# A change to a kernel

A Trainium2 kernel in raw Bass. Each change is traced through the code before it is run; then its result is given, and at the end why.

## The inputs

From the reference program:

~~~python
kernel_name = 'mk_sandwich_d2_jaxref_r8_6951f2'
~~~

The reference program's inputs, by name, type and shape:

~~~text
L0_attn_x: float32 [16, 512, 128]
L0_attn_A: float32 [128]
L0_attn_B: float32 [128, 128]
L0_attn_W: float32 [128, 128]
L0_attn_b: float32 [128]
L0_ffn_n1_w: float32 [128]
L0_ffn_n2_w: float32 [128]
L0_ffn_wq: float32 [128, 128]
L0_ffn_wk: float32 [128, 128]
L0_ffn_wv: float32 [128, 128]
L0_ffn_wo: float32 [128, 128]
L0_ffn_qn_w: float32 [8]
L0_ffn_kn_w: float32 [8]
L0_ffn_gate_w: float32 [4, 128]
L0_ffn_e0_up: float32 [256, 128]
L0_ffn_e0_down: float32 [128, 256]
L0_ffn_e1_w1: float32 [256, 128]
L0_ffn_e1_w2: float32 [256, 128]
L0_ffn_e1_down: float32 [128, 256]
L0_ffn_e2_l1: float32 [256, 128]
L0_ffn_e2_l2: float32 [256, 256]
L0_ffn_e2_l3: float32 [256, 256]
L0_ffn_e2_l4: float32 [128, 256]
L0_ffn_e3_down: float32 [128, 128]
L0_ffn_e3_up: float32 [256, 128]
L0_ffn_e3_out: float32 [128, 256]
L1_attn_Wa_w: float32 [32, 128]
L1_attn_Wa_b: float32 [32]
L1_attn_log_gamma: float32 []
L1_attn_WB_w: float32 [32, 128]
L1_attn_WB_b: float32 [32]
L1_attn_WC_w: float32 [128, 32]
L1_attn_WC_b: float32 [128]
L1_attn_D_skip: float32 [128]
L1_attn_ln_w: float32 [128]
L1_attn_ln_b: float32 [128]
L1_ffn_w_gate: int32 [384, 128]
L1_ffn_w_up: int32 [384, 128]
L1_ffn_w_down: int32 [128, 384]
~~~

## The kernel

This version passes the check below. Parts that the changes do not touch are left out, as marked.

~~~python
import math
from contextlib import ExitStack
import numpy as np
import concourse.bass as bass
from concourse import mybir
F32 = mybir.dt.float32
BF16 = mybir.dt.bfloat16
I32 = mybir.dt.int32
ALU = mybir.AluOpType
ACT = mybir.ActivationFunctionType
AX = mybir.AxisListType
P = 128
B, T, D = 16, 512, 128
NT = T // P
TILES = B * NT
LN_EPS = 1e-5
RMS_EPS = 1.1920929e-07
HEADS, HD = 16, 8
PAIRS = HEADS // 2
GROUP = 4
MASKED = 32
WIDE = D - MASKED
STATE = 32
# ... lines 24 to 35 left out
def constant_table():
# ... lines 37 to 45 left out
    turn = 2 * np.pi * ((n * f) % STATE) / STATE
    alt = (-1.0) ** np.arange(STATE)
    re, im = np.cos(turn), -np.sin(turn)
# ... lines 49 to 62 left out
    put("earlier", np.tile((e[None, :] < e[:, None]).astype(float).reshape(1, 16), (P, 1)))
    return c.astype(np.float32)
def pipeline(eng, depth, *stages, unroll=2):
    lead = -(-(depth + 1) // unroll) * unroll
    def peeled(step):
        for s, work in stages:
            if 0 <= step - s < B:
                work((step - s) // unroll, (step - s) % unroll)
    for step in range(lead):
        peeled(step)
    with eng.Fori(0, (B - lead) // unroll) as i:
        for n in range(unroll):
            for s, work in stages:
                p = (n - s) % unroll
# ... lines 77 to 95 stand in the diff
    return stat.unsqueeze(2).to_broadcast([P, NT, D])
def layer_stats(nc, dve, src, stats, moments):
    for t in range(NT):
        nc.vector.bn_stats(stats[:, t, :], src[:, t, :])
    dve.drain()
# ... lines 101 to 103 left out
def build(nc, io):
    with ExitStack() as whole:
        def sb(name, shape, dt=F32, ctx=whole):
            return ctx.enter_context(nc.sbuf_tensor(name, shape, dt))
        X = sb("X", [P, TILES, D])
        XL = sb("XL", [P, TILES, D])
# ... lines 110 to 112 left out
        bank = [whole.enter_context(nc.psum_tensor(f"bank{n}", [P, 512], F32)) for n in range(8)]
        stack = nc.dram_tensor("qk_parts", (B, 3, 2, P, T), BF16, kind="Internal").ap()
        values = nc.dram_tensor("v_ones", (B, P, NT * HEADS * (HD + 1)), F32, kind="Internal").ap()
        common = dict(scratch=(stack, values), nc=nc, io=io, X=X, XL=XL, const=const, ident=ident, minus_half=minus_half, bank=bank)
        for phase in PHASES:
            with ExitStack() as ctx:
                phase(ctx=ctx, sb=lambda name, shape, dt=F32, ctx=ctx: sb(name, shape, dt, ctx),
                      sem=lambda name, ctx=ctx: ctx.enter_context(nc.semaphore(name)), **common)
# ... lines 121 to 126 left out
def first_layer(nc, io, X, XL, const, ident, minus_half, bank, ctx, sb, sem, scratch):
    BT, WT = sb("s1_BT", [P, P]), sb("s1_WT", [P, P])
    Acol, Arow = sb("s1_A", [P, 1]), sb("s1_Abc", [P, T])
    bias, ones = sb("s1_bias", [1, NT * D]), sb("s1_ones", [1, P])
    stats, moments = sb("s1_stats", [P, NT, 6]), sb("s1_moments", [P, 2, 2, NT, 2])
    ve, rstd = sb("s1_ve", [P, 2, 2, NT]), sb("s1_rstd", [P, 2, 2, NT])
    xl, z = sb("s1_xl", [P, 2, NT, D]), sb("s1_z", [P, 2, NT, D])
# ... lines 134 to 138 left out
    xl_ready, turned, xT_ready, u_ready = sem("s1_xl_ready"), sem("s1_turned"), sem("s1_xT_ready"), sem("s1_u_ready")
# ... lines 140 to 144 left out
    with nc.Block() as block:
        @block.sync
        def _(sp):
            sp.dma_start(const[:, :], io["consts"][:, :]).then_inc(loaded, 16)
            for n in range(4):
                sp.dma_start(X[:, n * PIECE:(n + 1) * PIECE, :], x_dram[:, n * PIECE:(n + 1) * PIECE, :]).then_inc(x_in[n], 16)
                if n == 0:
# ... lines 152 to 154 left out
                    for t in range(NT):
                        sp.dma_start(bias[:, t * D:(t + 1) * D], io["b"].rearrange("(a f) -> a f", a=1)).then_inc(loaded, 16)
        @block.vector
        def _(dve):
# ... lines 159 to 162 left out
            def x_stats(i, p):
                b = 2 * i + p
                if isinstance(b, int):
# ... lines 166 to 169 left out
                layer_stats(nc, dve, tiles(X, b), stats, moments[:, p, 0, :, :])
                nc.vector.tensor_scalar(ve[:, p, 0, :], moments[:, p, 0, :, 1], LN_EPS, None, ALU.add).then_inc(var1, 1)
                dve.drain()
            def normalise(i, p):
                b = 2 * i + p
                dve.wait_ge(rstd1, b + 1)
                dve.wait_ge(turned, counted(b - 1))
                for t in range(NT):
                    last = nc.vector.tensor_scalar(xl[:, p, t, :], X[:, b * NT + t, :], moments[:, p, 0, t, 0:1],
# ... lines 179 to 181 left out
            def scan(i, p):
                b = 2 * i + p
                dve.wait_ge(u_ready, b + 1)
                dve.wait_ge(y_ready, counted(b - 1))
# ... lines 186 to 192 left out
            def normalise_y(i, p):
                b = 2 * i + p
                dve.wait_ge(rstd2, b + 1)
                dve.wait_ge(added, counted(b - 1))
# ... lines 197 to 203 left out
        def _(pool):
# ... lines 205 to 211 left out
            def add(i, p):
                b = 2 * i + p
                pool.wait_ge(z_ready, b + 1)
                nc.gpsimd.tensor_tensor(tiles(X, b), tiles(X, b), z[:, p, :, :], ALU.add).then_inc(added, 1)
            pipeline(pool, STAGES, (4, add), (0, invert_x), (3, invert_y))
        @block.scalar
        def _(act):
            def copy_xT(i, p):
                b = 2 * i + p
                act.wait_ge(turned, b + 1)
                act.wait_ge(u_ready, counted(b - 1))
# ... lines 223 to 225 left out
        def _(pe):
            pe.wait_ge(loaded, LOADS)
            pe.wait_ge(filled, 1)
            def turn(i, p):
                b = 2 * i + p
                pe.wait_ge(xl_ready, b + 1)
                pe.wait_ge(xT_ready, counted(b - 1))
                for t in range(NT):
                    last = nc.tensor.transpose(xT_bank[p][:, t * P:(t + 1) * P], xl[:, p, t, :], ident)
                last.then_inc(turned, 1)
            def project(i, p):
                b = 2 * i + p
                pe.wait_ge(xT_ready, b + 1)
                pe.wait_ge(h_ready, counted(b - 1))
                nc.tensor.matmul(u_bank[p][:, :], BT[:, :], xT[:, p, :], start=True, stop=True).then_inc(u_ready, 1)
            def output(i, p):
                b = 2 * i + p
                pe.wait_ge(h_ready, b + 1)
                pe.wait_ge(z_ready, counted(b - 1))
# ... lines 245 to 249 left out
            pipeline(pe, STAGES, (3, output), (2, project), (1, turn))
ROWS = SLOTS * HD * 2
SHIFTED = ROWS + 6
def qkv_layer(nc, io, X, XL, const, ident, minus_half, bank, ctx, sb, sem, scratch):
    STAGES = 7
    Wq, Wk, Wv = sb("q_Wq", [P, D]), sb("q_Wk", [P, D]), sb("q_Wv", [P, D])
# ... lines 256 to 258 left out
    h, hT = sb("q_h", [P, 2, NT, D]), sb("q_hT", [P, 2, T])
    sq, rroot, qn, rest = sb("q_sq", [P, 2, 2, T]), sb("q_rroot", [P, 2, 2, T]), sb("q_qn", [P, 2, 2, T]), sb("q_rest", [P, 2, 2, T])
# ... lines 261 to 263 left out
    var1, rstd1, h_ready, turned, hT_ready = sem("q_var"), sem("q_rstd"), sem("q_h_ready"), sem("q_turned"), sem("q_hT_ready")
# ... lines 265 to 270 left out
    stack, values = scratch
    with nc.Block() as block:
        @block.sync
        def _(sp):
            for dst, name in ((Wq, "WqT"), (Wk, "WkT"), (Wv, "WvT")):
                sp.dma_start(dst[:, :], io[name][:, :]).then_inc(loaded, 16)
            for n, name in enumerate(("n1_w", "qn_w", "kn_w")):
                sp.dma_start(cols[:, n:n + 1], column(io[name])).then_inc(loaded, 16)
            def store_v(i, p):
                b = 2 * i + p
                sp.wait_ge(v1_ready, b + 1)
                sp.dma_start(values[bass.ds(b, 1), :, :].rearrange("a p n -> (a p) n"),
                             v1[:, p, :, :, :].rearrange("p t h d -> p (t h d)")).then_inc(v_stored[p], 16)
            def store(i, p):
                b = 2 * i + p
                sp.wait_ge(low_ready, b + 1)
                sp.dma_start(stack[bass.ds(b, 1), :, :, :, :].rearrange("a c k r n -> (a r) c k n"),
                             parts[:, p, :, :, :]).then_inc(stored[p], 16)
            pipeline(sp, STAGES, (6, store), (4, store_v))
            for s in stored + v_stored:
                sp.wait_ge(s, B // 2 * 16)
        @block.vector
        def _(dve):
# ... lines 294 to 296 left out
            def x_stats(i, p):
                layer_stats(nc, dve, tiles(X, 2 * i + p), stats, moments[:, p, :, :])
# ... lines 299 to 302 left out
            def normalise(i, p):
                b = 2 * i + p
                dve.wait_ge(rstd1, b + 1)
                dve.wait_ge(turned, counted(b - 1))
                for t in range(NT):
                    nc.vector.tensor_scalar(XL[:, b * NT + t, :], X[:, b * NT + t, :], moments[:, p, t, 0:1], rstd[:, p, 0, t:t + 1],
                                            ALU.subtract, ALU.mult)
                    last = nc.vector.tensor_scalar(h[:, p, t, :], X[:, b * NT + t, :], moments[:, p, t, 0:1], rstd[:, p, 1, t:t + 1],
# ... lines 311 to 319 left out
            def leave(i, p):
                b = 2 * i + p
                dve.wait_ge(high_ready, b + 1)
                dve.wait_ge(low_ready, counted(b - 1))
                nc.vector.tensor_tensor(rest[:, p, :, :], qn[:, p, :, :], parts[:, p, 0, :, :], ALU.subtract).then_inc(rest_ready, 1)
            pipeline(dve, STAGES, (2, normalise), (4, norm), (0, x_stats), (5, leave))
        @block.gpsimd
        def _(pool):
# ... lines 328 to 331 left out
            def low(i, p):
                b = 2 * i + p
                pool.wait_ge(mid_ready, b + 1)
                nc.gpsimd.tensor_tensor(parts[:, p, 2, :, :], rest[:, p, :, :], parts[:, p, 1, :, :], ALU.subtract).then_inc(low_ready, 1)
            pipeline(pool, STAGES, (6, low), (0, invert))
        @block.scalar
        def _(act):
            act.wait_ge(loaded, 96)
            act.wait_ge(filled, 1)
            def copy_hT(i, p):
                b = 2 * i + p
                act.wait_ge(turned, b + 1)
                act.wait_ge(v_ready, counted(b - 1))
                nc.scalar.activation(hT[:, p, :], hT_bank[:, :], ACT.Copy, scale=cols[:, 0:1]).then_inc(hT_ready, 1)
            def squares(i, p):
                b = 2 * i + p
                act.wait_ge(qk_ready, b + 1)
                act.wait_ge(mean_ready, counted(b - 1))
# ... lines 350 to 355 left out
            def roots(i, p):
                b = 2 * i + p
                act.wait_ge(mean_ready, b + 1)
                act.wait_ge(qn_ready, counted(b - 1))
# ... lines 360 to 367 left out
            def mid(i, p):
                act.wait_ge(rest_ready, 2 * i + p + 1)
                nc.scalar.activation(parts[:, p, 1, :, :], rest[:, p, :, :], ACT.Copy).then_inc(mid_ready, 1)
            pipeline(act, STAGES, (6, mid), (4, roots), (3, squares), (5, high), (2, copy_hT))
        @block.tensor
        def _(pe):
            pe.wait_ge(loaded, 96)
            def turn(i, p):
# ... lines 376 to 380 left out
                last.then_inc(turned, 1)
            def project(i, p):
                b = 2 * i + p
                pe.wait_ge(hT_ready, b + 1)
                pe.wait_ge(qn_ready, counted(b - 1))
# ... lines 386 to 398 left out
            pipeline(pe, STAGES, (4, means), (3, project), (2, turn))
SCORE_UNITS = [(0, (h,)) for h in range(4)] + [(1, (h,)) for h in range(4)] + [(2, (0, 1)), (2, (2, 3)), (3, (0, 1, 2, 3))]
MAX_UNITS = [(0, (0, 1, 2, 3)), (1, (0, 1)), (1, (2, 3))] + [(2, (h,)) for h in range(4)] + [(3, (h,)) for h in range(4)]
UNITS = len(SCORE_UNITS)
GROUPS = HEADS // GROUP
SCORES = UNITS * GROUPS
# ... lines 405 to 430 stand in the diff
    V = sb("a_V", [P, 2, NT, HEADS, HD + 1])
    Wo = sb("a_Wo", [P, WIDE])
    identb, maskb = sb("a_identb", [P, P], BF16), sb("a_maskb", [P, P], BF16)
    E = [sb(f"a_E{kt}", [P, GROUP, T - P * kt]) for kt in range(NT)]
    neg = sb("a_neg", [P, NT, 2, PAIRS])
    nb, nr = sb("a_nb", [P, 2, NT, 2, 4], BF16), sb("a_nr", [P, NT, 2, 4])
    nparts = sb("a_nparts", [P, NT, 2, 3, 4])
    shiftT = sb("a_shiftT", [24, T], BF16)
    outT, inv = sb("a_outT", [P, T]), sb("a_inv", [P, NT * GROUP])
    ao, aoT = sb("a_ao", [P, NT, D]), sb("a_aoT", [P, T])
    loaded, prepared, ones_ready = sem("a_loaded"), sem("a_prepared"), sem("a_ones_ready")
    zeroed, pool_zeroed = sem("a_zeroed"), sem("a_pool_zeroed")
    stacked = [[sem(f"a_stacked{p}{hf}") for hf in range(2)] for p in range(2)]
    v_in = [sem("a_v_in0"), sem("a_v_in1")]
    score_ready, exp_done, kept = sem("a_score_ready"), sem("a_exp_done"), sem("a_kept")
    max_ready, max_taken, nparts_ready, shift_turned = sem("a_max_ready"), sem("a_max_taken"), sem("a_nparts"), sem("a_shift_turned")
    shift_copied, shift_in = sem("a_shift_copied"), [sem("a_shift_in0"), sem("a_shift_in1")]
    pv_done, outT_ready, turned, ao_ready = sem("a_pv_done"), sem("a_outT_ready"), sem("a_turned"), sem("a_ao_ready")
    ao_turned, aoT_ready, wo_ready, wo_taken = sem("a_ao_turned"), sem("a_aoT_ready"), sem("a_wo_ready"), sem("a_wo_taken")
    pool_tick = sem("a_pool_tick")
    score_bank, max_bank, pv_bank, turn_bank, misc_bank = bank[0:3], bank[3:5], bank[5], bank[6], bank[7]
    SCALE = float(HD) ** -0.5
    n_pv = GROUPS * NT
    def stack_count(b, p):
        return ((b + p) // 2 + 1) * 192 if isinstance(b, int) else (b - p) * 96 + 192 * (p + 1)
# ... lines 456 to 475 stand in the diff
        ops.memset(K[ROWS:SHIFTED, p, 1, :, :], 1.0)
        eng.drain()
        return ops.memset(K[ROWS:ROWS + 3, p, 1, :, :], 0.0)
    with nc.Block() as block:
        @block.sync
        def _(sp):
            sp.dma_start(Wo[:, :], io["WoT"][:, :]).then_inc(loaded, 16)
            def load(b, p, hf):
                pairs = slice(4 * hf, 4 * hf + 4)
                if not (isinstance(b, int) and b < 2):
                    sp.wait_ge(score_ready, (b - 2) * SCORES + (hf + 1) * SCORES // 2)
                for par in range(2):
                    src = stack[bass.ds(b, 1), :, :, par * 64:par * 64 + 64, :].rearrange("a c k (d r) n -> (a c) k d r n", r=PAIRS)
                    slot = 0
                    for c in range(3):
                        rows = slice((par * SLOTS + slot) * HD, (par * SLOTS + slot + 3 - c) * HD)
                        sp.dma_start(Q[rows, p, pairs, :],
                                     src[c:c + 1, 0, :, pairs, :].to_broadcast([3 - c, HD, 4, T])).then_inc(stacked[p][hf], 16)
                        sp.dma_start(K[rows, p, par, pairs, :],
                                     src[0:3 - c, 1, :, pairs, :]).then_inc(stacked[p][hf], 16)
                        slot += 3 - c
            def load_v(b, p):
                if not (isinstance(b, int) and b < 2):
                    sp.wait_ge(pv_done, (b - 1) * n_pv)
                sp.dma_start(V[:, p, :, :, :].rearrange("p t h d -> p (t h d)"),
                             values[bass.ds(b, 1), :, :].rearrange("a p n -> (a p) n")).then_inc(v_in[p], 16)
            def shift(m, p, hf):
                sp.wait_ge(shift_copied, 2 * m + hf + 1)
                sp.dma_start(Q[ROWS:SHIFTED, p, 4 * hf:4 * hf + 4, :], shiftT[:, :]).then_inc(shift_in[hf], 16)
            sp.wait_ge(zeroed, 1)
            load(0, 0, 0)
            load(0, 0, 1)
            load_v(0, 0)
            sp.wait_ge(pool_zeroed, 1)
            load(1, 1, 0)
            shift(0, 0, 0)
            load(1, 1, 1)
            load_v(1, 1)
            shift(0, 0, 1)
            with sp.Fori(0, B // 2 - 1) as i:
# ... lines 516 to 523 stand in the diff
        @block.tensor
        def _(pe):
            pe.wait_ge(loaded, 16)
            pe.wait_ge(prepared, 1)
            def step(kind, g, k, b, p):
                m, mp = b + 1, 1 - p
                im = (m - mp) // 2 if isinstance(m, int) else None
                if kind == "score":
# ... lines 532 to 540 stand in the diff
                        last = nc.tensor.matmul(score_bank[n % 3][:, x * wide:(x + 1) * wide], K[0:SHIFTED, p, h % 2, h // 2, kt * P:(kt + 1) * P],
                                                Q[0:SHIFTED, p, h // 2, kt * P:T], start=True, stop=True)
                    last.then_inc(score_ready, 1)
                if kind == "max":
# ... lines 545 to 552 stand in the diff
                        at = x * wide
                        nc.tensor.matmul(max_bank[n % 2][:, at:at + wide], Q[0:ROWS, mp, h // 2, qt * P:(qt + 1) * P],
                                         K[0:ROWS, mp, h % 2, h // 2, 0:wide], start=True, stop=False)
                        last = nc.tensor.matmul(max_bank[n % 2][:, at + wide - P:at + wide], identb[:, :], maskb[:, :],
                                                start=False, stop=True)
# ... lines 558 to 600 stand in the diff
                    if isinstance(b, int) and b < 0 and g == 1:
                        pe.wait_ge(ones_ready, 2)
            run(pe, step)
        @block.scalar
        def _(act):
            def step(kind, g, k, b, p):
                m, mp = b + 1, 1 - p
# ... lines 608 to 630 stand in the diff
        def _(dve):
            nc.vector.memset(K[:, 0, :, :, :].bitcast(F32), 0.0).then_inc(zeroed, 1)
            nc.vector.memset(pv_bank[:, :], 0.0)
            nc.vector.tensor_copy(identb[:, :], ident)
            nc.vector.tensor_copy(maskb[:, :], const_part(const, "mask")).then_inc(prepared, 1)
            shift_rows(nc.vector, dve, 0).then_inc(ones_ready, 1)
            dve.drain()
            def step(kind, g, k, b, p):
                m = b + 1
# ... lines 640 to 648 stand in the diff
                        dst = neg[:, qt, h0 % 2, h0 // 2:h0 // 2 + 1]
                    elif nh == 2:
                        dst = neg[:, qt, 0:2, h0 // 2]
                    else:
                        dst = neg[:, qt, :, h0 // 2:h0 // 2 + 2].rearrange("p r a -> p a r")
# ... lines 654 to 660 stand in the diff
                    nc.vector.tensor_tensor(ao[:, :, 32 * g:32 * g + 32].rearrange("p t (j d) -> p t j d", d=HD),
                                            o[:, :, 0:HD].rearrange("p (t j) d -> p t j d", t=NT),
                                            inv[:, :].rearrange("p (t j) -> p t j", t=NT).unsqueeze(3).to_broadcast([P, NT, GROUP, HD]),
# ... lines 664 to 671 stand in the diff
        def _(pool):
            nc.gpsimd.memset(K[:, 1, :, :, :].bitcast(F32), 0.0).then_inc(pool_zeroed, 1)
            shift_rows(nc.gpsimd, pool, 1).then_inc(ones_ready, 1)
            pool.drain()
            def step(kind, g, k, b, p):
# ... lines 677 to 690 stand in the diff
                    pool.drain()
                    nc.gpsimd.tensor_copy(nparts[:, :, :, 0, :], nb[:, 0, :, :, :])
                    nc.gpsimd.tensor_tensor(nr[:, :, :, :], src, nb[:, 0, :, :, :], ALU.subtract)
                    pool.drain()
                    nc.gpsimd.tensor_copy(nb[:, 1, :, :, :], nr[:, :, :, :])
                    pool.drain()
                    nc.gpsimd.tensor_copy(nparts[:, :, :, 1, :], nb[:, 1, :, :, :])
                    nc.gpsimd.tensor_tensor(nparts[:, :, :, 2, :], nr[:, :, :, :], nb[:, 1, :, :, :], ALU.subtract).then_inc(nparts_ready, 1)
                    pool.drain()
            run(pool, step)
# ... lines 701 to 707 left out
MOE_TO = {"e0u": "H0", "e1a": "S1", "e1b": "H1", "e2a": "G1", "e3a": "G3", "e2b": "G2", "e3b": "H3", "e2c": "G4"}
MOE_LAST = {0: "H0", 1: "H1", 2: "G4", 3: "H3"}
def expert_layer(nc, io, X, XL, const, ident, minus_half, bank, ctx, sb, sem, scratch):
# ... lines 711 to 719 left out
    xf, z = sb("e_xf", [P, 2, NT, D]), sb("e_z", [P, 2, NT, D])
# ... lines 721 to 727 left out
    names = "var1 rstd1 var2 rstd2 xf_ready turned xfT_ready logits_ready logits_taken diff_ready exp_ready up_ready act_done mul_done out_ready out_taken z_ready added"
    (var1, rstd1, var2, rstd2, xf_ready, turned, xfT_ready, logits_ready, logits_taken, diff_ready, exp_ready, up_ready, act_done,
# ... lines 730 to 736 left out
    def up_free(eng, n, b):
# ... lines 738 to 740 left out
        if name == "e1b":
            eng.wait_ge(mul_done, b + 1)
        else:
            eng.wait_ge(act_done, b * n_act + act_at[name] + 1)
    def made(eng, name, b):
        if name == "H1":
            eng.wait_ge(mul_done, b + 1)
        elif name != "x":
            src = [k for k, v in MOE_TO.items() if v == name][0]
            eng.wait_ge(act_done, b * n_act + act_at[src] + 1)
    with nc.Block() as block:
# ... lines 752 to 761 left out
        def _(pe):
            pe.wait_ge(loaded, LOADS)
            def turn(i, p):
# ... lines 765 to 769 left out
                last.then_inc(turned, 1)
            def score(i, p):
# ... lines 772 to 778 left out
            def experts(i, p, steps):
                b = 2 * i + p
                for step in steps:
                    if step[0] == "up":
                        _, name, src, n_in, n_chunks = step
                        n = up_at[name]
                        up_free(pe, n, b)
                        made(pe, src, b)
                        for c in range(n_chunks):
                            for k in range(n_in):
                                rhs = xfT[:, p, :] if src == "x" else hid[src][:, k, :]
# ... lines 790 to 792 left out
                    else:
                        e = step[1]
# ... lines 795 to 804 left out
            pipeline(pe, STAGES, (3, lambda i, p: experts(i, p, MOE_ORDER[:half])), (2, score),
                     (3, lambda i, p: experts(i, p, MOE_ORDER[half:])), (1, turn))
        @block.scalar
        def _(act):
            act.wait_ge(loaded, LOADS)
            def copy_xfT(i, p):
                b = 2 * i + p
                act.wait_ge(turned, b + 1)
                nc.scalar.activation(xfT[:, p, :], xT_bank[:, :], ACT.Copy, scale=n2w[:, 0:1]).then_inc(xfT_ready, 1)
            def functions(i, p):
                b = 2 * i + p
                for n, (_, name, _, _, n_chunks) in enumerate(MOE_UPS):
                    if name == "e1b":
                        continue
                    act.wait_ge(up_ready, b * n_up + n + 1)
                    dst = hid[MOE_TO[name]]
# ... lines 821 to 824 left out
                    for c in range(n_chunks):
                        last = nc.scalar.activation(dst[:, c, :], up_banks[n % 2][c][:, :], ACT.Silu if name == "e1a" else ACT.Gelu)
# ... lines 827 to 829 left out
        def _(pool):
# ... lines 831 to 842 left out
            def add(i, p):
                b = 2 * i + p
                pool.wait_ge(z_ready, b + 1)
                nc.gpsimd.tensor_tensor(tiles(X, b), tiles(X, b), z[:, p, :, :], ALU.add).then_inc(added, 1)
            pipeline(pool, STAGES, (5, add), (0, invert_x), (2, exponentials), (4, invert_y))
        @block.vector
        def _(dve):
            earlier = const_part(const, "earlier").rearrange("p (i j) -> p i j", i=EXPERTS)
            def f_stats(i, p):
                layer_stats(nc, dve, tiles(XL, 2 * i + p), stats, moments)
# ... lines 853 to 856 left out
            def scale(i, p):
                b = 2 * i + p
                dve.wait_ge(rstd1, b + 1)
                dve.wait_ge(turned, counted(b - 1))
                for t in range(NT):
                    last = nc.vector.tensor_scalar(xf[:, p, t, :], XL[:, b * NT + t, :], rstd[:, p, 0, t:t + 1], None, ALU.mult)
                last.then_inc(xf_ready, 1)
                dve.drain()
            def differences(i, p):
# ... lines 866 to 873 left out
                nc.vector.tensor_reduce(out=top[:, :], in_=lg[:, :, :], axis=AX.X, op=ALU.max)
# ... lines 875 to 878 left out
            def weights(i, p):
                dve.wait_ge(exp_ready, 2 * i + p + 1)
                nc.vector.tensor_reduce(out=top[:, :], in_=pr[:, :, :], axis=AX.X, op=ALU.add)
# ... lines 882 to 895 left out
                nc.vector.tensor_reduce(out=tv[:, :, :], in_=cmp1[:, :, :, :], axis=AX.X, op=ALU.add)
# ... lines 897 to 927 left out
            def normalise_y(i, p):
                b = 2 * i + p
                dve.wait_ge(rstd2, b + 1)
                dve.wait_ge(added, counted(b - 1))
# ... lines 932 to 942 left out
def spectral_layer(nc, io, X, XL, const, ident, minus_half, bank, ctx, sb, sem, scratch):
# ... lines 944 to 950 left out
    A = sb("s3_A", [P, 2, SETS, T])
# ... lines 952 to 958 left out
    xn_ready, turned, xnT_ready, au_ready, au_taken = (sem(f"s3_{x}") for x in ("xn_ready", "turned", "xnT_ready", "au_ready", "au_taken"))
    xnT_bank, a_bank, u_bank = bank[0], bank[1], bank[2]
    LOADS = 16 * (9 + NT)
    with nc.Block() as block:
        @block.sync
        def _(sp):
# ... lines 965 to 971 left out
            for t in range(NT):
                sp.dma_start(out_b[:, t * D:(t + 1) * D], bcast_rows(io["WC_b"])).then_inc(loaded, 16)
        @block.vector
        def _(dve):
# ... lines 976 to 983 left out
            def normalise(i, p):
                b, q = 4 * i + p, p % 2
                dve.wait_ge(rstd1, b + 1)
                dve.wait_ge(turned, counted(b - 1))
# ... lines 988 to 1008 left out
        def _(act):
            act.wait_ge(loaded, LOADS)
            nc.scalar.activation(cols[:, 5:6], cols[:, 4:5], ACT.Sigmoid).then_inc(gamma_ready, 1)
            def copy_xnT(i, p):
                b = 4 * i + p
                act.wait_ge(turned, b + 1)
                act.wait_ge(au_ready, counted(b - 1))
# ... lines 1016 to 1023 left out
        def _(pe):
            pe.wait_ge(loaded, LOADS)
            def turn(i, p):
# ... lines 1027 to 1031 left out
                last.then_inc(turned, 1)
            def project(i, p):
# ... lines 1034 to 1044 left out
    with nc.Block() as block:
# ... lines 1046 to 1061 left out
        def _(act):
            for n in range(4):
                for s in range(SETS):
                    act.wait_ge(spec_ready, 2 * n + s + 1)
                    dst = A[:, n % 2, s, :] if n < 2 else hp_h[:, n % 2, 0, s * T:(s + 1) * T]
                    nc.scalar.activation(dst, bank[2 * n + s][:, :], ACT.Copy).then_inc(spec_taken, 1)
# ... lines 1068 to 1082 left out
        def _(dve):
# ... lines 1084 to 1101 left out
            by_re, by_im, step = by[:, 0, :, :], by[:, 1, :, :], by[:, 2, :, :]
# ... lines 1103 to 1155 left out
    with nc.Block() as block:
        @block.tensor
        def _(pe):
            def states(i, p):
                half = p // 4
                if p % 4 == 0:
                    lhs = slice(half * P, (half + 1) * P)
                    pe.wait_ge(h_taken, counted(2 * i + half - 1))
# ... lines 1164 to 1166 left out
            def output(i, p):
                b, j, half = 8 * i + p, p % 4, p // 4
                pe.wait_ge(h_taken, 2 * i + half + 1)
                pe.wait_ge(y_taken, counted(b - 1))
# ... lines 1171 to 1179 left out
        def _(act):
            def take(i, p):
                half = p // 4
                if p % 4 == 0:
                    act.wait_ge(h_ready, 2 * i + half + 1)
                    act.wait_ge(y_ready, counted(8 * i + 4 * half - 4))
# ... lines 1186 to 1188 left out
        def _(pool):
            def skips(i, p):
                b = 8 * i + p
                pool.wait_ge(y_taken, counted(b - 1))
# ... lines 1193 to 1197 left out
            def add(i, p):
                b = 8 * i + p
                pool.wait_ge(z_ready, b + 1)
                nc.gpsimd.tensor_tensor(tiles(X, b), tiles(X, b), z[:, p % 2, :, :], ALU.add).then_inc(added, 1)
            pipeline(pool, 4, (0, skips), (2, invert), (3, add), unroll=8)
        @block.vector
        def _(dve):
# ... lines 1205 to 1214 left out
            def normalise_y(i, p):
                b, q = 8 * i + p, p % 2
                dve.wait_ge(rstd2, b + 1)
                dve.wait_ge(added, counted(b - 1))
# ... lines 1219 to 1224 left out
def swiglu_layer(nc, io, X, XL, const, ident, minus_half, bank, ctx, sb, sem, scratch):
# ... lines 1226 to 1237 left out
    xl_ready, turned, xT_ready = sem("s4_xl_ready"), sem("s4_turned"), sem("s4_xT_ready")
# ... lines 1239 to 1243 left out
    with nc.Block() as block:
        @block.sync
        def _(sp):
# ... lines 1247 to 1250 left out
            with sp.Fori(0, B) as b:
                sp.wait_ge(added, b + 1)
                sp.dma_start(out_dram[:, bass.ds(b * NT, NT), :], tiles(X, b)).then_inc(stored, 16)
            sp.wait_ge(stored, 16 * B)
        @block.vector
        def _(dve):
# ... lines 1257 to 1267 left out
            def normalise(i, p):
                b = 2 * i + p
                dve.wait_ge(rstd1, b + 1)
                dve.wait_ge(turned, counted(b - 1))
# ... lines 1272 to 1276 left out
            def gate(i, p):
                b = 2 * i + p
                dve.wait_ge(yT_ready, counted(b - 1))
# ... lines 1280 to 1289 left out
            def normalise_y(i, p):
                b = 2 * i + p
                dve.wait_ge(rstd2, b + 1)
                dve.wait_ge(added, counted(b - 1))
# ... lines 1294 to 1300 left out
        def _(pool):
# ... lines 1302 to 1307 left out
            def add(i, p):
                b = 2 * i + p
                pool.wait_ge(z_ready, b + 1)
                nc.gpsimd.tensor_tensor(tiles(X, b), tiles(X, b), z[:, p, :, :], ALU.add).then_inc(added, 1)
            pipeline(pool, STAGES, (5, add), (0, invert_x), (4, invert_y))
        @block.scalar
        def _(act):
            def copy_xT(i, p):
                b = 2 * i + p
                act.wait_ge(turned, b + 1)
                act.wait_ge(up_ready, counted(HC * (b - 1)))
                nc.scalar.activation(xT[:, p, :], xT_bank[:, :], ACT.Copy).then_inc(xT_ready, 1)
            def silus(i, p):
                b = 2 * i + p
                for c in range(HC):
                    act.wait_ge(gate_ready, HC * b + c + 1)
                    act.wait_ge(hid_ready, counted(HC * b + c - 1))
                    nc.scalar.activation(silu[:, (p + c) % 2, :], gate_bank[(p + c) % 2][:, :], ACT.Silu).then_inc(silu_ready, 1)
            def copy_yT(i, p):
                b = 2 * i + p
                act.wait_ge(yT_ready, b + 1)
                act.wait_ge(y_ready, counted(b - 1))
# ... lines 1330 to 1332 left out
        def _(pe):
            pe.wait_ge(scaled, 1)
            def turn(i, p):
# ... lines 1336 to 1340 left out
                last.then_inc(turned, 1)
            def gate_and_up(i, p):
                b = 2 * i + p
                pe.wait_ge(xT_ready, b + 1)
                for c in range(HC):
                    pe.wait_ge(silu_ready, counted(HC * b + c - 1))
                    nc.tensor.matmul(gate_bank[(p + c) % 2][:, :], wg[:, c * P:(c + 1) * P], xT[:, p, :], start=True,
                                     stop=True).then_inc(gate_ready, 1)
                    pe.wait_ge(hid_ready, counted(HC * b + c - 1))
# ... lines 1350 to 1358 left out
            def turn_y(i, p):
                b = 2 * i + p
                pe.wait_ge(yT_copied, b + 1)
                pe.wait_ge(z_ready, counted(b - 1))
# ... lines 1363 to 1366 left out
def load_only(nc, io, X, XL, const, ident, minus_half, bank, ctx, sb, sem, scratch):
    l = sem("lo_in")
    with nc.Block() as block:
        @block.sync
        def _(sp):
            sp.dma_start(const[:, :], io["consts"][:, :]).then_inc(l, 16)
            sp.dma_start(X[:, :, :], io["x"].rearrange("b (t p) f -> p (b t) f", p=P)).then_inc(l, 16)
# ... lines 1374 to 1377 left out
def store_only(nc, io, X, XL, const, ident, minus_half, bank, ctx, sb, sem, scratch):
    out_done = sem("so_out")
    with nc.Block() as block:
        @block.sync
        def _(sp):
            sp.dma_start(io["out"].rearrange("b (t p) f -> p (b t) f", p=P), X[:, :, :]).then_inc(out_done, 16)
# ... lines 1384 to 1422 left out
~~~

## The check

Each version is built for the chip and then run in the instruction-level simulator with its race detector on. The run must end, and the outputs must be finite and agree with the reference within bounds. A version can fail by a data race, a semaphore race, a deadlock, NaN or inf, wrong values, a read of memory that it has not written, or a refusal by the build. The simulator fills memory that was never written with NaN and refuses most reads of bytes that still belong to an earlier tile. The race detector takes semaphore waits and drains, with what follows from them, as order. Queue order serves between TensorE's matmuls and transposes, except in the row-tile case below; on another engine it does not order a compute instruction's write after an earlier compute instruction's read, whatever the distance. It also counts as data races, when nothing orders them, two engines on one PSUM bank and 32-partition quadrant, reads included; two matmuls from different row tiles of one tiling mode into one bank and quadrant; and two Pool instructions in which different Q7 cores both read or both write the same 16 partitions, the cores being counted from each operand's start partition. A wait on an engine's compute instruction covers its earlier compute instructions. Most reads of SBUF or PSUM bytes last written under another tensor's name are refused, padding included.

## Change 1, to the kernel above

~~~diff
--- before.py
+++ after.py
@@ -77,19 +77,21 @@
                 work(i + (lead + n - s - p) // unroll, p)
     for step in range(B, B + depth - 1):
         peeled(step)
+class Linear:
+    def __init__(self, i, per, rest):
+        self.i, self.per, self.rest = i, per, rest
+    def __add__(self, n):
+        return Linear(self.i, self.per, self.rest + n)
+    def __sub__(self, n):
+        return Linear(self.i, self.per, self.rest - n)
+    def __mul__(self, n):
+        return Linear(self.i, self.per * n, self.rest * n)
+    def __rmul__(self, n):
+        return self * n
 def counted(n):
+    if isinstance(n, Linear):
+        return n.i * n.per + n.rest
     return max(n, 0) if isinstance(n, int) else n
-def in_twos(eng, first, second):
-    first(0, 0)
-    with eng.Fori(0, B // 2 - 1) as i:
-        first(i, 1)
-        second(i, 0)
-        first(i + 1, 0)
-        second(i, 1)
-    last = B // 2 - 1
-    first(last, 1)
-    second(last, 0)
-    second(last, 1)
 def tiles(buf, b):
     return buf[:, bass.ds(b * NT, NT), :]
 def per_tile(stat):
@@ -405,26 +407,26 @@
 LAST_OF_TILE = {max(k for k, u in enumerate(SCORE_UNITS) if u[0] == kt): kt for kt in range(NT)}
 def order_of_work():
     for g in range(GROUPS):
+        before, back = (g - 1) % GROUPS, int(g == 0)
         for k in range(UNITS):
-            yield "score", g, k
-            yield "max", g, k
-            if g and k == 1:
-                yield "values", g - 1, 2
-            if g and k == 4:
-                yield "values", g - 1, 3
-            if g and k == 8:
-                yield "turn", g - 1, 0
+            yield "score", g, k, 0
+            yield "max", g, k, 0
+            if k == 1:
+                yield "values", before, 2, back
+            if k == 4:
+                yield "values", before, 3, back
+            if k == 8:
+                yield "turn", before, 0, back
             if k == 7:
-                yield "values", g, 0
+                yield "values", g, 0, 0
             if k == 10:
-                yield "values", g, 1
+                yield "values", g, 1, 0
+            if g == 0 and k == 10:
+                yield "project", 0, 0, 1
+            if g == 1 and k == 1:
+                yield "shift", 1, 0, 1
             if g == 2 and k == 6:
-                yield "shift", 0, 0
-    yield "values", 3, 2
-    yield "values", 3, 3
-    yield "turn", 3, 0
-    yield "project", 0, 0
-    yield "shift", 1, 0
+                yield "shift", 0, 0, 0
 def attention_layer(nc, io, X, XL, const, ident, minus_half, bank, ctx, sb, sem, scratch):
     stack, values = scratch
     Q, K = sb("a_Q", [P, 2, PAIRS, T], BF16), sb("a_K", [P, 2, 2, PAIRS, T], BF16)
@@ -456,20 +458,25 @@
     def v_count(b, p):
         return (b // 2 + 1) * 16 if isinstance(b, int) else (b - p) * 8 + 16
     def run(eng, step):
+        def around(b, p):
+            for kind, g, k, back in order_of_work():
+                if isinstance(b, int) and (b == B - 1 or b == B) and kind in ("max", "shift") and b + 1 - back >= B:
+                    continue
+                if isinstance(b, int) and (b == 0 and back and kind != "shift" or b == B and not back):
+                    continue
+                step(kind, g, k, b - back, (p + back) % 2)
         for g in range(GROUPS):
             for k in range(UNITS):
                 step("max", g, k, -1, 1)
             if g == 1:
                 step("shift", 0, 0, -1, 1)
-        step("shift", 1, 0, -1, 1)
-        with eng.Fori(0, B // 2 - 1) as i:
+        around(0, 0)
+        around(1, 1)
+        with eng.Fori(1, B // 2 - 1) as i:
             for p in range(2):
-                for kind, g, k in order_of_work():
-                    step(kind, g, k, 2 * i + p, p)
-        for b in (B - 2, B - 1):
-            for kind, g, k in order_of_work():
-                if b < B - 1 or kind not in ("max", "shift"):
-                    step(kind, g, k, b, b % 2)
+                around(Linear(i, 2, p), p)
+        for b in range(B - 2, B + 1):
+            around(b, b % 2)
     def shift_rows(ops, eng, p):
         eng.drain()
         ops.memset(K[ROWS:ROWS + 3, p, 0, :, :], 1.0)
@@ -516,8 +523,8 @@
                 for p in range(2):
                     load(2 * i + p + 2, p, 0)
                     shift(2 * i + p + 1, 1 - p, 0)
+                    load(2 * i + p + 2, p, 1)
                     shift(2 * i + p + 1, 1 - p, 1)
-                    load(2 * i + p + 2, p, 1)
                     load_v(2 * i + p + 2, p)
             shift(B - 1, 1, 0)
             shift(B - 1, 1, 1)
@@ -532,9 +539,8 @@
                     n = g * UNITS + k
                     kt, heads = SCORE_UNITS[k]
                     if k == 0 and g % 2 == 0:
-                        pe.wait_ge(shift_in[g // 2], 16 * (b + 1))
-                    if n >= 3:
-                        pe.wait_ge(exp_done, b * SCORES + n - 2)
+                        pe.wait_ge(shift_in[g // 2], counted(16 * (b + 1)))
+                    pe.wait_ge(exp_done, counted(b * SCORES + n - 2))
                     wide = T - P * kt
                     for x, j in enumerate(heads):
                         h = GROUP * g + j
@@ -545,8 +551,8 @@
                     n = g * UNITS + k
                     qt, heads = MAX_UNITS[k]
                     if k == 0 and g % 2 == 0:
-                        pe.wait_ge(stacked[mp][g // 2], stack_count(b, p))
-                    pe.wait_ge(max_taken, m * SCORES + max(n - 1, 0))
+                        pe.wait_ge(stacked[mp][g // 2], counted(stack_count(b, p)))
+                    pe.wait_ge(max_taken, counted(m * SCORES + max(n - 1, 0)))
                     wide = P * (qt + 1)
                     for x, j in enumerate(heads):
                         h = GROUP * g + j
@@ -558,43 +564,43 @@
                     last.then_inc(max_ready, 1)
                 if kind == "values":
                     kt = k
-                    pe.wait_ge(kept, b * n_pv + g * NT + kt + 1)
+                    pe.wait_ge(kept, counted(b * n_pv + g * NT + kt + 1))
                     if kt == 0:
-                        pe.wait_ge(outT_ready, b * GROUPS + g)
+                        pe.wait_ge(outT_ready, counted(b * GROUPS + g))
                         if g == 0:
-                            pe.wait_ge(v_in[p], v_count(b, p))
+                            pe.wait_ge(v_in[p], counted(v_count(b, p)))
                     for j in range(GROUP):
                         last = nc.tensor.matmul(pv_bank[32 * j:32 * j + HD + 1, kt * P:T], V[:, p, kt, GROUP * g + j, :], E[kt][:, j, :],
                                                 start=(kt == 0), stop=(kt == NT - 1))
                     last.then_inc(pv_done, 1)
                 if kind == "turn":
-                    pe.wait_ge(outT_ready, b * GROUPS + g + 1)
+                    pe.wait_ge(outT_ready, counted(b * GROUPS + g + 1))
                     if g:
-                        pe.wait_ge(ao_ready, b * GROUPS + g)
+                        pe.wait_ge(ao_ready, counted(b * GROUPS + g))
                     else:
-                        pe.wait_ge(aoT_ready, b)
+                        pe.wait_ge(aoT_ready, counted(b))
                     for t in range(NT):
                         last = nc.tensor.transpose(turn_bank[:, t * P:(t + 1) * P], outT[:, t * P:(t + 1) * P], ident)
                     last.then_inc(turned, 1)
                 if kind == "project":
-                    pe.wait_ge(ao_ready, (b + 1) * GROUPS)
+                    pe.wait_ge(ao_ready, counted((b + 1) * GROUPS))
                     for t in range(NT):
                         last = nc.tensor.transpose(turn_bank[:, t * P:(t + 1) * P], ao[:, t, :], ident)
                     last.then_inc(ao_turned, 1)
-                    pe.wait_ge(aoT_ready, b + 1)
-                    pe.wait_ge(shift_copied, 2 * m if isinstance(b, int) and m == B else 2 * m + 1)
+                    pe.wait_ge(aoT_ready, counted(b + 1))
+                    pe.wait_ge(shift_copied, counted(2 * m if isinstance(b, int) and m == B else 2 * m + 1))
                     for t in range(NT):
                         last = nc.tensor.matmul(misc_bank[:, t * WIDE:(t + 1) * WIDE], aoT[:, t * P:(t + 1) * P], Wo[:, :],
                                                 start=True, stop=True)
                     last.then_inc(wo_ready, 1)
                 if kind == "shift":
-                    pe.wait_ge(nparts_ready, 2 * m + g + 1)
+                    pe.wait_ge(nparts_ready, counted(2 * m + g + 1))
                     if g == 0:
-                        pe.wait_ge(shift_copied, 2 * m)
+                        pe.wait_ge(shift_copied, counted(2 * m))
                     elif isinstance(b, int) and b < 0:
                         pe.wait_ge(shift_copied, 1)
                     else:
-                        pe.wait_ge(wo_taken, b + 1)
+                        pe.wait_ge(wo_taken, counted(b + 1))
                     for t in range(NT):
                         last = nc.tensor.transpose(misc_bank[0:24, t * P:(t + 1) * P], nparts[:, t, :, :, :].rearrange("p a r c -> p (a r c)"), ident)
                     last.then_inc(shift_turned, 1)
@@ -608,23 +614,22 @@
                 if kind == "score":
                     n = g * UNITS + k
                     kt, heads = SCORE_UNITS[k]
-                    act.wait_ge(score_ready, b * SCORES + n + 1)
-                    if g:
-                        act.wait_ge(pv_done, b * n_pv + (g - 1) * NT + kt + 1)
+                    act.wait_ge(score_ready, counted(b * SCORES + n + 1))
+                    act.wait_ge(pv_done, counted(b * n_pv + (g - 1) * NT + kt + 1))
                     wide = T - P * kt
                     nc.scalar.activation(E[kt][:, heads[0]:heads[-1] + 1, :],
                                          score_bank[n % 3][:, 0:len(heads) * wide].rearrange("p (h q) -> p h q", q=wide),
                                          ACT.Exp, scale=SCALE).then_inc(exp_done, 1)
                 if kind == "values" and k == NT - 1:
-                    act.wait_ge(pv_done, b * n_pv + g * NT + NT)
-                    act.wait_ge(turned, b * GROUPS + g)
+                    act.wait_ge(pv_done, counted(b * n_pv + g * NT + NT))
+                    act.wait_ge(turned, counted(b * GROUPS + g))
                     nc.scalar.activation(outT[:, :], pv_bank[:, :], ACT.Copy).then_inc(outT_ready, 1)
                 if kind == "project":
-                    act.wait_ge(ao_turned, b + 1)
+                    act.wait_ge(ao_turned, counted(b + 1))
                     nc.scalar.activation(aoT[:, :], turn_bank[:, :], ACT.Copy).then_inc(aoT_ready, 1)
                 if kind == "shift":
-                    act.wait_ge(shift_turned, 2 * m + g + 1)
-                    act.wait_ge(shift_in[1 - g], 16 * m if g == 0 else 16 * (m + 1))
+                    act.wait_ge(shift_turned, counted(2 * m + g + 1))
+                    act.wait_ge(shift_in[1 - g], counted(16 * m if g == 0 else 16 * (m + 1)))
                     nc.scalar.activation(shiftT[:, :], misc_bank[0:24, :], ACT.Copy).then_inc(shift_copied, 1)
             run(act, step)
         @block.vector
@@ -640,9 +645,9 @@
                 if kind == "max":
                     n = g * UNITS + k
                     qt, heads = MAX_UNITS[k]
-                    dve.wait_ge(max_ready, m * SCORES + n + 1)
+                    dve.wait_ge(max_ready, counted(m * SCORES + n + 1))
                     if k == 0:
-                        dve.wait_ge(nparts_ready, 2 * m)
+                        dve.wait_ge(nparts_ready, counted(2 * m))
                     wide, h0, nh = P * (qt + 1), GROUP * g + heads[0], len(heads)
                     src = max_bank[n % 2][:, 0:nh * wide].rearrange("p (h q) -> p h q", q=wide)
                     if nh == 1:
@@ -654,7 +659,7 @@
                         src = src.rearrange("p (a r) q -> p a r q", r=2)
                     nc.vector.tensor_reduce(out=dst, in_=src, axis=AX.X, op=ALU.max, negate=True).then_inc(max_taken, 1)
                 if kind == "turn":
-                    dve.wait_ge(turned, b * GROUPS + g + 1)
+                    dve.wait_ge(turned, counted(b * GROUPS + g + 1))
                     o = turn_bank[:, :].rearrange("p (n c) -> p n c", c=32)
                     nc.vector.reciprocal(inv[:, :], o[:, :, HD])
                     dve.drain()
@@ -664,8 +669,8 @@
                                             ALU.mult).then_inc(ao_ready, 1)
                     dve.drain()
                 if kind == "project":
-                    dve.wait_ge(wo_ready, b + 1)
-                    dst = XL[:, bass.ds(b * NT, NT), MASKED:D]
+                    dve.wait_ge(wo_ready, counted(b + 1))
+                    dst = XL[:, bass.ds(counted(b * NT), NT), MASKED:D]
                     nc.vector.tensor_tensor(dst, misc_bank[:, 0:NT * WIDE].rearrange("p (t f) -> p t f", t=NT), dst, ALU.add).then_inc(wo_taken, 1)
             run(dve, step)
         @block.gpsimd
@@ -677,14 +682,14 @@
                 m = b + 1
                 if kind == "score" and k in LAST_OF_TILE:
                     kt = LAST_OF_TILE[k]
-                    pool.wait_ge(exp_done, b * SCORES + g * UNITS + k + 1)
+                    pool.wait_ge(exp_done, counted(b * SCORES + g * UNITS + k + 1))
                     pool.sem_inc(pool_tick, 1)
                     nc.gpsimd.affine_select(out=E[kt][:, :, 0:P], in_=E[kt][:, :, 0:P], compare_op=ALU.is_ge, fill=0.0, base=0,
                                             pattern=[[0, GROUP], [1, P]], channel_multiplier=-1).then_inc(kept, 1)
                 if kind == "max" and g % 2 == 1 and k == UNITS - 1:
                     hf = g // 2
-                    pool.wait_ge(max_taken, m * SCORES + (g + 1) * UNITS)
-                    pool.wait_ge(shift_turned, 2 * m + hf)
+                    pool.wait_ge(max_taken, counted(m * SCORES + (g + 1) * UNITS))
+                    pool.wait_ge(shift_turned, counted(2 * m + hf))
                     pool.sem_inc(pool_tick, 1)
                     src = neg[:, :, :, 4 * hf:4 * hf + 4]
                     nc.gpsimd.tensor_copy(nb[:, 0, :, :, :], src)
~~~

### Trace

**Step 1, the hunks.**
- `in_twos` goes. `Linear` and a new `counted` arrive; they carry batch indices `per*i + rest`.
- `order_of_work` gains a fourth field `back`. Values 2 and 3, turn, project and shift 1 of the last batch move into the next batch. Touches pv_bank (bank 5), turn_bank (6), misc_bank (7), E, outT, ao, aoT, nparts.
- `run` gains `around`; Fori now runs 1..6, with batches 0, 1, 14, 15 and a tail 16 peeled.
- sync: `load(..., p, 1)` now stands before `shift(..., 1)`.
- tensor score: the `if n >= 3` guard on `exp_done` goes; the wait is `counted(b * SCORES + n - 2)`. Touches score_bank 0 to 2.
- tensor max, values, turn, project, shift: waits wrapped in `counted`.
- scalar: the `pv_done` wait loses `if g:`; the others are wrapped.
- vector and gpsimd: waits wrapped, and the XL index too.

**Step 2, Linear.** Does the arithmetic hold? `16 * (b + 1)` uses `__rmul__`; `b * SCORES + n - 2` gives `88*i + 44*rest + n - 2`. `stack_count` for b=2i, p=0 gives 192i+192, which is m=2i+1 on buffer 1. For p=1 it gives 192i+384, which is m=2i+2 on buffer 0. Both match the integer form. With back=1, p=0 the XL index is 8i-4, at i=1 this is 4 and at i=6 it is 44, inside 64 tiles. `v_count` runs only for `kt == 0` with g=0, always back 0. The expressions are sound.

**Step 3, the peeled ends.** At b=0, only the shift survives among the back items, with b=-1, p=1, m=0. At b=15, max and shift 0 fall to `b + 1 - back >= B`, while shift 1 has 15 and runs. At b=16, only values 3,2, values 3,3, turn 3 and project remain, with b=15, p=1. Shifts number 2 for each m from 0 to 15, so the last project's wait for `2 * m` = 32 is reachable.

**Step 4, ones rows.** `pe.wait_ge(ones_ready, 2)` sits in the shift with b<0 and g=1, now at batch 0, g=1, k=1. Scores of batch 0, g=0 read `K[0:SHIFTED, 0, ...]` earlier. Is that read ordered after the vector memsets? The vector engine does `shift_rows(nc.vector, dve, 0)` and `dve.drain()` before any reduce. The tensor engine has waited for `max_taken` up to 42 in the prologue. Those waits cover buffer 0. Buffer 1, from Pool, is first scored in batch 1, after the ones wait.

**Step 5, sync queue.** Prologue: `shift(0,0,1)` needs shift_copied 2, made at batch 0, g=1, k=1. Before it stand load(1,1,1) and load_v(1,1), free of waits, so the max units of m=1 are fed. In the loop for batch b, load half 1 needs score_ready 44b+44 and shift half 1 needs shift_copied 2b+4, made at batch b+1, g=1, k=1. Then load_v needs pv_done 16(b+1), made at batch b+1, g=0, k=4. The scores of group 2 in batch b+1 wait for that shift and come later. No cycle appears.

**Step 6, misc_bank and nparts.** Batch b order is project(b-1), shift 1 of m=b, shift 0 of m=b+1. Shift 1 waits wo_taken b; shift 0 waits shift_copied 2b+2; project(b) waits 2b+3. Each names the preceding user. Pool's nparts rewrite for m=b+1, half 0, at g=1, k=10 waits shift_turned 2b+2, met at k=1. shiftT is kept by `shift_in[1 - g]`. All closed.

**Step 7, E and pv_bank across batches.** Scalar at g=0, kt=2 (k=8) waits pv_done 16b-1, issued at k=1; kt=3 (k=10) waits 16b, issued at k=4. For b=0 the count is at most 0. Values (g,0) wait `outT_ready` b*4+g, the copy scalar makes after its score k=4. These are ordered and acyclic.

**Step 8, score banks across batches.** `score_bank[n % 3]` uses n = g*11+k, restarting at 0 in each batch. SCORES = 44, and 44 % 3 = 2, so the rotation does not continue over the batch edge. Units 41, 42, 43 of batch 0 use banks 2, 0, 1. Batch 1, n=0 uses bank 0, last held by unit 42. Scalar has finished reading unit 42 only at exp_done 43. The new wait is 44+0-2 = 42, which covers units 0..41. For n=1, bank 1 was last held by unit 43, needing 44, and the wait is 43. For n=2, bank 2 held unit 41, and 44 is ample. Inside a batch, n=3 waits 44b+1, which is right.

**Step 9, does another wait close it?** In the old order, values 3,3 waited `kept` for the last tile before the next batch's score, which implied exp_done 44; that now comes after k=4. What precedes batch 1, n=0 on the tensor queue:
- score 43 of batch 0, with exp_done 41;
- max 43 (m=1), with max_taken 44+42, a vector count;
- values 3,1, with kept 14, implying exp_done through unit 40 (33+7+1 = 41);
- `shift_in[0]` 32, from the copy at g=2, k=6.

Can the vector engine carry it? Its max k=0 of m=2 waits nparts_ready 4, which Pool makes after waiting exp_done 44. The tensor engine sees that reduce only through max_taken 89, first waited for at max n=2. Scores n=0 and n=1 are both earlier; max n=0 and n=1 wait 88 only. score_ready and sync's loads give no later scalar ordering either.

So the matmul into bank 0 and scalar's Exp read of bank 0 for unit 42 are unordered: same bank, all quadrants, two engines. The Trainium skill's PSUM page says such an access pair is neither arbitrated nor stalled, and raises a collision. With exp_done at 42, unit 42's activation is exactly the one in progress or next.

**Step 10, weighing.** The remaining moves are ordered and no deadlock or build fault shows. The first fault is at the edge from batch 0 to batch 1, on bank 0, and it recurs at each edge. Overwritten scores could also give wrong values, but the race detector would meet the unordered pair first. The forecast is a data race between the tensor engine's score matmul and scalar's Exp read.

Verdict before the run: it fails with a data race (chance of passing: 4 in 100).

### Result

The version failed with a data race.

~~~text
PsumBankConflict: PSUM bank conflict (core 0): PE WRITE(bank0) and the earlier Activation READ(bank0) both use PSUM bank 0, partitions 0-31, and nothing orders them: the earlier instruction is Activation instruction #209 and engine PE is only synchronized with Activation instructions through #208.
Prior Instruction I-5340 : ACT Activation wait:S[a_pv_done]>=11 out=[dt.float32@a_E2_set+512:[[1024, 128], [1, 512]]] in=[dt.float32@bank0_set:[[512, 128], [1, 512]], 0, 0.3535533905932738, 0] func=ActivationFunctionType.Exp  update:S[a_exp_done]++1
Current Instruction I-2886 :  PE Matmult wait:S[a_exp_done]>=42 out=[dt.float32@bank0_set:[[512, 128], [1, 512]]] in=[dt.bfloat16@a_Q_set+4096:[[8192, 102], [1, 512]], dt.bfloat16@a_K_set+8192:[[16384, 102], [1, 128]]] start_tensor_calc=True stop_tensor_calc=True tile_size=(128, 128) tile_position=(0, 0)  update:S[a_score_ready]++1
~~~

## Trying a fix

Steps 8 and 9 found this fault: PE waits for `a_exp_done` 42 before writing bank0, ordering it only through Activation #208, while #209 still reads. At n=1, bank1 has the same one-count shortfall. The waits must reach 44b-1 and 44b, leaving n=2 unchanged.

~~~diff
--- before.py
+++ after.py
@@ -541,5 +541,5 @@
                     if k == 0 and g % 2 == 0:
                         pe.wait_ge(shift_in[g // 2], counted(16 * (b + 1)))
-                    pe.wait_ge(exp_done, counted(b * SCORES + n - 2))
+                    pe.wait_ge(exp_done, counted(b * SCORES + n - 1 - int(n > 1)))
                     wide = T - P * kt
                     for x, j in enumerate(heads):
~~~

Batch 1 now waits for 43, 44 and 44 at its first three scores, covering units 42, 43 and 41; later units keep their counts. Scalar reaches 44 without any next-batch score: its last two activations need `pv_done` 11 and 12, issued in group 3 at k=1 and k=4. No deadlock is added. The remaining risk is a fault of the reordered shifts, projections or peeled ends, though their recounted waits close. Chance of passing: 87 in 100.

The patched version passed the check.

The patched version passed, which bears out the trace's forecast of one fault at the batch edge; it was not run on a chip. The patch cures the fault. The count of 44b at n=2 is two above bank 2's need of 44b-2, but n=1 already waits for 44b, so it adds no order. The patch keeps the whole reordering. No other printed place needs mending.

## Why change 1 failed

Two engines on one PSUM bank and quadrant must be ordered, reads included. The check says so, and the Trainium skill's PSUM page adds that overlap raises `PSUM_COLLISION`, with colliding reads returning wrong data. Before the change, `values` 3,3 ran ahead of the next batch's first score, and its wait on `kept` implied `exp_done` 44. On a chip the failing version is exposed too (not run).

The trace in hindsight. Steps 8 and 9 decided the case, and both hold: step 8 by the shortfall of one at n=0 and n=1, step 9 by showing that neither `kept` 14, nor `shift_in[0]` 32, nor `max_taken` 88 carries the missing order. The failing run stopped at n=0 of batch 1, so it never reported the n=1 pair and left most of steps 3 and 5 untested. The patched version ran to the end, through the loop and the tail, which agrees with both steps: the last waits are met and no deadlock appears. The n=1 count was not tested apart from the n=0 count and rests on the arithmetic.

To carry over. When work that carried an implied wait is moved past a batch edge, recompute each buffer's last user across that edge. A rotation `n % 3` whose `n` restarts needs its own count at the edge wherever the batch length is not a multiple of 3, unless another wait already carries that order.
